# A change to a kernel

A Trainium2 kernel in Tile for eight cores. Each change is traced through the code before it is run; then its result is given, and at the end why.

## The inputs

From the reference program:

~~~python
kernel_name = 'mk_adj_preln_d1_adj_r2_c908dc'
_drawn_inputs = setup_float32
def setup_float32(seed: int=0):
    np.random.seed(seed)
    _w = jnp.asarray
    def _rec_inputs():
        import jax
        import jax.numpy as jnp
        _gk = jax.random.key(0)
        x = -8.776e-05 + 1 * jax.random.normal(jax.random.fold_in(_gk, 1), (10000, 128), jnp.float32)
        _a = jax.random.bernoulli(jax.random.fold_in(_gk, 2), 0.0002, (10000, 10000))
        _a = jnp.logical_or(_a, jnp.eye(10000, dtype=bool))
        _af = _a.astype(jnp.float32)
        _af = _af * jax.random.uniform(jax.random.fold_in(_gk, 3), (10000, 10000), jnp.float32, 0.05, 1)
        adj = _af
        return (x, adj)
    x, adj = _rec_inputs()
    def _L0_gnn_setup():
        import jax, jax.numpy as jnp
        import numpy as np
        N_USER = 10000
        N_ITEM = 10000
        HID = 128
        key = jax.random.key(0)
        k1, k2, k3, k4, k5, k6, k7 = jax.random.split(key, 7)
        scale = 1.0 / np.sqrt(HID)
        return {'user_feat': jax.random.normal(k1, (N_USER, HID), dtype=jnp.float32), 'item_feat': jax.random.normal(k2, (N_ITEM, HID), dtype=jnp.float32), 'adj': jax.random.uniform(k3, (N_USER, N_ITEM), dtype=jnp.float32), 'W_item': jax.random.uniform(k4, (HID, HID), dtype=jnp.float32, minval=-scale, maxval=scale), 'b_item': jax.random.uniform(k5, (HID,), dtype=jnp.float32, minval=-scale, maxval=scale), 'W_user': jax.random.uniform(k6, (HID, HID), dtype=jnp.float32, minval=-scale, maxval=scale), 'b_user': jax.random.uniform(k7, (HID,), dtype=jnp.float32, minval=-scale, maxval=scale)}
    _L0_gnn_all = _L0_gnn_setup()
    _L0_gnn_in = {k: v for k, v in _L0_gnn_all.items() if k in ('item_feat', 'W_item', 'b_item', 'W_user', 'b_user')}
    del _L0_gnn_all
    return {'x': x, 'adj': adj, 'L0_gnn_item_feat': _L0_gnn_in['item_feat'], 'L0_gnn_W_item': _L0_gnn_in['W_item'], 'L0_gnn_b_item': _L0_gnn_in['b_item'], 'L0_gnn_W_user': _L0_gnn_in['W_user'], 'L0_gnn_b_user': _L0_gnn_in['b_user']}
def setup_float32(seed=0):
    import zlib
    import numpy as np
    out = dict(_drawn_inputs(seed))
    spreads = {}
    factors = {}
    for name, (base, spread) in spreads.items():
        noise = np.random.default_rng([zlib.crc32(name.encode()), seed]).standard_normal(out[name].shape)
        drawn = base * np.exp(spread * noise) if base else spread * noise
        out[name] = jnp.asarray(drawn.astype(out[name].dtype))
    for name, factor in factors.items():
        out[name] = (out[name] * factor).astype(out[name].dtype)
    return out
def setup_inputs():
    return {k: jnp.asarray(v).astype(jnp.bfloat16) for k, v in setup_float32(0).items()}
~~~

## The kernel

This version passes the check below.

~~~python
from concourse import bass, mybir, masks
from concourse.libnrt import CoreAddress, get_dma_mask_from_physical
from concourse.replica_groups import logical_to_physical_core_id
BF = mybir.dt.bfloat16
F32 = mybir.dt.float32
U32 = mybir.dt.uint32
AF = mybir.ActivationFunctionType
OP = mybir.AluOpType
E = mybir.EngineType
GROUP = [list(range(8))]
P = 128
R0 = 1152
R = 1264
NT = 10
NNAT = 6
LAST_SPLIT = [(20, 30), (30, 36), (36, 40)]
def input_shard_spec():
    return {"L0_gnn_item_feat": (("core_b", "hbm"), None)}
def peer(arm, rank):
    phys = logical_to_physical_core_id(arm.logical - arm.logical % 8 + rank, arm.node_id_4)
    to = CoreAddress.from_physical(phys)
    same = phys == arm.pa.phys
    return to, (0xFFFF if same else get_dma_mask_from_physical(arm.pa.phys, phys))
def kernel(tc, ins, outs):
    nc = tc.nc
    adj, x, out = ins["adj"], ins["x"], outs[0]
    feat = ins["L0_gnn_item_feat"]
    pid = nc.sync.partition_id()
    with (
        tc.sbuf_pool(name="const", bufs=1) as cp,
        tc.sbuf_pool(name="tr", bufs=6) as trp,
        tc.psum_pool(name="ps", bufs=2) as psp,
        tc.psum_pool(name="pso", bufs=4) as pso,
        tc.manual_schedule(engines={E.SP, E.DVE, E.Activation, E.PE}),
    ):
        fl = cp.tile([P, 10, 2 * P], BF, name="fl")
        wi = cp.tile([P, P], BF, name="wi")
        wu = cp.tile([P, P], BF, name="wu")
        bias = cp.tile([P, P], BF, name="bias")
        bi = cp.tile([P, P], BF, name="bi")
        ident = cp.tile([P, P], BF, name="ident")
        ones = cp.tile([P, P], BF, name="ones")
        eps = cp.tile([P, 1], F32, name="eps")
        xs = cp.tile([P, NT, P], BF, name="xs")
        natl = [cp.tile([P, 4, 64 * (b - a)], BF, name=f"natl{a}") for a, b in LAST_SPLIT]
        nat = [cp.tile([P, 4, 1280], BF, name=f"nat{i}") for i in range(NNAT)]
        nc.scalar.dma_start(out=wi[:], in_=ins["L0_gnn_W_item"][:, :])
        nc.sync.dma_start(out=fl[:, 0:5, :], in_=feat[0:1280, :].rearrange("(q p e) f -> p q (e f)", p=P, e=2))
        nc.sync.dma_start(out=fl[:, 5:9, :], in_=feat[1280:2304, :].rearrange("(q p e) f -> p q (e f)", p=P, e=2))
        masks.make_identity(nc, ident[:])
        nc.vector.memset(eps[:], 1e-5)
        warm = cp.tile([P, 1], F32, name="warm")
        nc.scalar.activation(warm[:], eps[:], AF.Sqrt)
        nc.vector.memset(fl[96:128, 9, :], 0.0)
        nc.vector.memset(bias[:], 0.0)
        nc.vector.memset(ones[:], 0.0)
        nc.vector.memset(ones[0:1, :], 1.0)
        nc.vector.memset(xs[:, 8:10, :], 0.0)
        nc.sync.dma_start(out=fl[0:98, 9, :], in_=feat[2304:2500, :].rearrange("(p e) f -> p (e f)", e=2))
        nc.scalar.dma_start(out=bi[:], in_=ins["L0_gnn_b_item"][:].rearrange("(o f) -> o f", o=1).broadcast_to([P, P]))
        nc.gpsimd.dma_start(out=bias[0:1, :], in_=ins["L0_gnn_b_user"][:].rearrange("(o f) -> o f", o=1))
        nc.gpsimd.dma_start(out=wu[:], in_=ins["L0_gnn_W_user"][:, :])
        pid_a = nc.scalar.partition_id()
        def first_row(eng, p):
            return nc.s_assert_within(eng.snap(R * p - (R - R0) * ((p + 7) // 8)), 0, 10000 - R,
                                      skip_runtime_bounds_check_because="partition_id is in range(8)")
        first, first_a = first_row(nc.sync, pid), first_row(nc.scalar, pid_a)
        def x_load():
            nc.sync.dma_start(out=xs[:, 0:8, :].rearrange("p (s e) f -> p s (e f)", e=2),
                              in_=x[bass.ds(first, 1024), :].rearrange("(s p e) f -> p s (e f)", p=P, e=2))
            nc.sync.dma_start(out=xs[0:120, 8:10, :].rearrange("p e f -> p (e f)"),
                              in_=x[bass.ds(first + 1024, 240), :].rearrange("(p e) f -> p (e f)", e=2))
        for n in natl:
            nc.gpsimd.memset(n[:, 2:4, :], 0.0)
        nc.gpsimd.memset(natl[-1][:, :, 2500 - 64 * LAST_SPLIT[-1][0]:], 0.0)
        for i in range(1, NNAT, 2):
            nc.gpsimd.memset(nat[i][:, :, 1220:1280], 0.0)
        wT = cp.tile([P, 2, P], BF, name="wT")
        pw = psp.tile([P, 4, P], BF, name="ptr")
        nc.tensor.transpose(pw[:, 0, :], wi[:], ident[:])
        nc.scalar.copy(wT[:, 0, :], pw[:, 0, :])
        hl = cp.tile([P, 20, P], BF, name="hl")
        fT = cp.tile([P, 20, P], BF, name="fT")
        flv = fl[:].rearrange("p q (e f) -> p (q e) f", e=2)
        hcopies = []
        pts = {}
        def f_transposes(g):
            pts[g] = psp.tile([P, 4, P], BF, name="ptr")
            for k in range(4):
                nc.tensor.transpose(pts[g][:, k, :], flv[:, 4 * g + k, :], ident[:])
            nc.scalar.copy(fT[:, 4 * g:4 * g + 4, :], pts[g][:])
        f_transposes(0)
        for g in range(5):
            if g < 4:
                f_transposes(g + 1)
            ph = psp.tile([P, 4, P], F32, name="ph")
            for k in range(4):
                u = 4 * g + k
                nc.tensor.matmul(ph[:, k, :], lhsT=fT[:, u, :], rhs=wT[:, 0, :], start=True, stop=True)
            hcopies.append(nc.vector.tensor_tensor(hl[:, 4 * g:4 * g + 4, :], ph[:],
                                                   bi[:].rearrange("p (o f) -> p o f", o=1).broadcast_to([P, 4, P]),
                                                   OP.add))
        hs = [cp.tile([P, 4, 10 * P], BF, name=f"hs{i}") for i in range(2)]
        every = cp.tile([P, 7, 5, 2 * P], BF, name="every")
        osb = cp.tile([P, NT, P], BF, name="osb")
        uT = cp.tile([P, NT, P], BF, name="uT")
        un = cp.tile([P, NT, P], BF, name="un")
        st = cp.tile([P, NT, 6], F32, name="st")
        mv = cp.tile([P, NT, 2], F32, name="mv")
        rstd = cp.tile([P, NT], F32, name="rstd")
        nmr = cp.tile([P, NT], F32, name="nmr")
        def user_branch():
            for t in range(NT):
                nc.vector.bn_stats(st[:, t, :], xs[:, t, :])
            for t in range(NT):
                nc.vector.bn_aggr(mv[:, t, :], st[:, t, :])
            nc.scalar.activation(rstd[:], mv[:, :, 1], AF.Sqrt, bias=eps[:], scale=1.0)
            nc.vector.reciprocal(rstd[:], rstd[:])
            nc.vector.scalar_tensor_tensor(nmr[:], mv[:, :, 0], -1.0, rstd[:], OP.mult, OP.mult)
            for t in range(NT):
                nc.scalar.activation(un[:, t, :], xs[:, t, :], AF.Identity, bias=nmr[:, t:t + 1],
                                     scale=rstd[:, t:t + 1])
        def user_transposes():
            pw = psp.tile([P, 4, P], BF, name="ptr")
            nc.tensor.transpose(pw[:, 0, :], wu[:], ident[:])
            nc.scalar.copy(wT[:, 1, :], pw[:, 0, :])
            for t0 in range(0, NT, 4):
                n = min(4, NT - t0)
                pt = psp.tile([P, 4, P], BF, name="ptr")
                for k in range(n):
                    nc.tensor.transpose(pt[:, k, :], un[:, t0 + k, :], ident[:])
                nc.scalar.activation(uT[:, t0:t0 + n, :], pt[:, 0:n, :], AF.Relu)
        def hblk(q, e):
            o = (2 * (q % 20 // 4) + e) * P
            return hs[q // 20][:, q % 4, o:o + P]
        pos = {}
        gates = {(0, 1, 0): [2], (0, 1, 3): [4]}
        def load(t, hf):
            s, eo = t // 2, t % 2
            n = nat[(2 * t + hf) % NNAT]
            tr = trp.tile([P, 20, 4, 64], BF, name="tr")
            parts = [(20 * hf, 20 * hf + 20, n)]
            if t == NT - 1 and hf == 1:
                parts = [(qa, qb, natl[i]) for i, (qa, qb) in enumerate(LAST_SPLIT)]
            for qa, qb, n in parts:
                w = min(64 * qb, 2500) - 64 * qa
                rows = adj[bass.ds(first + 256 * s, 256 if s < 4 else 240), :]
                rows = rows.rearrange("(m e) (a j) -> e m a j", e=2, a=4)[eo][:, :, 64 * qa:64 * qa + w]
                for bl in range(4 if s < 4 else 3):
                    d = nc.sync.dma_start(out=n[:, bl, 0:w],
                                          in_=rows[32 * bl:32 * bl + 32].rearrange("r a j -> a r j"),
                                          **({"cond": pid > 0} if s == 4 and bl == 2 else {}))
                    for h in gates.get((t, hf, bl), []):
                        tc.add_manual_dep(d.ins, hcopies[h].ins.name,
                                          mybir.DependencyInfo(mybir.DependencyClass.Sync,
                                                               mybir.DependencyReason.DATA))
                if s == 4:
                    rows = adj[bass.ds(first_a + 1024, 240), :].rearrange("(m e) (a j) -> e a m j", e=2, a=4)[eo]
                    for a in range(4):
                        nc.scalar.dma_start(out=n[32 * a:32 * a + 24, 3, 0:w],
                                            in_=rows[a, 96:120, 64 * qa:64 * qa + w], cond=pid_a > 0)
                ql = qa - 20 * hf
                nq = qb - qa
                nc.vector.transpose(
                    tr[:, ql:ql + nq].bitcast(U32).rearrange("p q b r -> p b q r"),
                    n[:, :, 0:64 * nq].bitcast(U32).rearrange("p b (q r) -> p b q r", r=32))
            return tr
        def mms(t, hf, tr):
            if hf == 0:
                pos[t] = pso.tile([P, P], F32, name="po")
            po = pos[t]
            for ql in range(20):
                q = hf * 20 + ql
                trv = tr[:, ql, :, :].rearrange("p b (r e) -> p (b r) e", e=2)
                for e in range(2):
                    nc.tensor.matmul(po[:], lhsT=trv[:, :, e], rhs=hblk(q, e), start=(q == 0 and e == 0), stop=False)
        def umm(t):
            nc.tensor.matmul(pos[t][:], lhsT=uT[:, t, :], rhs=wT[:, 1, :], start=False, stop=False)
            nc.tensor.matmul(pos[t][:], lhsT=ones[:], rhs=bias[:], start=False, stop=True)
        with tc.collective(replica_groups=GROUP, shared_outs=[hs[0][:], hs[1][:], every[:]], sems=7) as cc:
            for hf in range(2):
                for arm in tc.SwitchCoreId([E.Pool], n=128):
                    me = arm.logical % 8
                    k = me % 4
                    xf = []
                    for i in range(4):
                        dsts = []
                        for r in range(me - k, me - k + 4):
                            to, m = peer(arm, r)
                            assert m == 0xFFFF
                            dsts.append(bass.Dst(hs[hf][32 * k:32 * k + 32, i, :], rid=to.rid, pnc=to.pnc,
                                                 write_sem=cc.sems[hf].sem))
                        src = hl[32 * i:32 * i + 32, 10 * hf:10 * hf + 10, :].rearrange("p u f -> p (u f)")
                        xf.append(bass.RemoteDMATransfer(dma_engine_mask=0xF << (4 * i), srcs=[src], dsts=dsts))
                    cc.remote_dma_fused(xf)
            for hf in range(2):
                cc.wait_inc(cc.sems[hf], 64, acquire=[hs[hf][:]])
            def epi(t):
                nc.vector.scalar_tensor_tensor(osb[:, t, :], pos.pop(t)[:], 0.0, xs[:, t, :], OP.max, OP.add)
                s = t // 2
                last = s == 4
                if t % 2 == 0 and not last:
                    return
                t0 = t if last else t - 1
                sem = cc.sems[2 + s]
                r0 = 256 * s
                dst = out[R0:, :].rearrange("(k i) f -> i k f", k=7)[r0:min(r0 + 256, R)]
                own = out[r0:min(r0 + 256, R0), :].rearrange("(p e) f -> p (e f)", e=2)
                for arm in tc.SwitchCoreId([E.Pool], n=128):
                    me = arm.logical % 8
                    if me > 0:
                        to, m = peer(arm, 0)
                        cc.remote_dma(every[:, me - 1, s, P * (t0 % 2):P * (t % 2 + 1)],
                                      osb[:, t0:t + 1, :].rearrange("p e f -> p (e f)"),
                                      remote_sem=sem, pid=to.pnc, routing_id=to.rid, dma_engine_mask=m)
                    elif t % 2 == 1:
                        total = sum(bin(peer(arm, r)[1]).count("1") for r in range(1, 8))
                        if not last:
                            nc.gpsimd.dma_start(out=own, in_=osb[:, t0:t + 1, :].rearrange("p e f -> p (e f)"))
                        cc.wait_inc(sem, total * (2 if last else 1), acquire=[every[:, :, s, :]])
                        if not last:
                            nc.gpsimd.dma_start(out=dst.rearrange("(p e) k f -> p k (e f)", e=2),
                                                in_=every[:, :, s, :])
                if last and t % 2 == 1:
                    for arm in tc.SwitchCoreId([E.SP], n=128):
                        if arm.logical % 8 == 0:
                            nc.sync.dma_start(out=own, in_=osb[0:64, 8:10, :].rearrange("p e f -> p (e f)"))
                            dv = dst.rearrange("(p e) k f -> p k (e f)", e=2)
                            nc.sync.dma_start(out=dv, in_=every[0:120, :, s, :])
            due = {}
            for t in range(NT - 1):
                due.setdefault(2 * t + 2 + max(0, 3 - t), []).append(t)
            trs = [load(0, 0)]
            x_load()
            trs.append(load(0, 1))
            user_branch()
            mms(0, 0, trs[0])
            mms(0, 1, trs[1])
            user_transposes()
            umm(0)
            for i in range(2, 2 * NT):
                tr = load(i // 2, i % 2)
                mms(i // 2, i % 2, tr)
                if i % 2:
                    umm(i // 2)
                for t in due.get(i, []):
                    epi(t)
            epi(NT - 1)
~~~

## The check

Each version is built for the chip and then run in the instruction-level simulator with its race detector on. The run must end, and the outputs must be finite and agree with the reference within bounds. A version can fail by a data race, a semaphore race, a deadlock, NaN or inf, wrong values, a read of memory that it has not written, or a refusal by the build. The simulator fills memory that was never written with NaN and refuses most reads of bytes that still belong to an earlier tile. Tile gives a tile its slot at its first write; tiles of one tag take their slots in the order in which the code first writes them, while other ready work may be reordered; a deadlock over slots is found when the kernel is built.

## Change 1, to the kernel above

~~~diff
--- before.py
+++ after.py
@@ -13,7 +13,7 @@
 R = 1264
 NT = 10
 NNAT = 6
-LAST_SPLIT = [(20, 30), (30, 36), (36, 40)]
+LAST_SPLIT = [(20, 32), (32, 40)]
 def input_shard_spec():
     return {"L0_gnn_item_feat": (("core_b", "hbm"), None)}
 def peer(arm, rank):
@@ -42,7 +42,7 @@
         ones = cp.tile([P, P], BF, name="ones")
         eps = cp.tile([P, 1], F32, name="eps")
         xs = cp.tile([P, NT, P], BF, name="xs")
-        natl = [cp.tile([P, 4, 64 * (b - a)], BF, name=f"natl{a}") for a, b in LAST_SPLIT]
+        natl = [cp.tile([P, 3, 64 * (b - a)], BF, name=f"natl{a}") for a, b in LAST_SPLIT]
         nat = [cp.tile([P, 4, 1280], BF, name=f"nat{i}") for i in range(NNAT)]
         nc.scalar.dma_start(out=wi[:], in_=ins["L0_gnn_W_item"][:, :])
         nc.sync.dma_start(out=fl[:, 0:5, :], in_=feat[0:1280, :].rearrange("(q p e) f -> p q (e f)", p=P, e=2))
@@ -60,18 +60,17 @@
         nc.scalar.dma_start(out=bi[:], in_=ins["L0_gnn_b_item"][:].rearrange("(o f) -> o f", o=1).broadcast_to([P, P]))
         nc.gpsimd.dma_start(out=bias[0:1, :], in_=ins["L0_gnn_b_user"][:].rearrange("(o f) -> o f", o=1))
         nc.gpsimd.dma_start(out=wu[:], in_=ins["L0_gnn_W_user"][:, :])
-        pid_a = nc.scalar.partition_id()
-        def first_row(eng, p):
-            return nc.s_assert_within(eng.snap(R * p - (R - R0) * ((p + 7) // 8)), 0, 10000 - R,
-                                      skip_runtime_bounds_check_because="partition_id is in range(8)")
-        first, first_a = first_row(nc.sync, pid), first_row(nc.scalar, pid_a)
+        first = nc.s_assert_within(nc.sync.snap(R * pid - (R - R0) * ((pid + 7) // 8)), 0, 10000 - R,
+                                   skip_runtime_bounds_check_because="partition_id is in range(8)")
         def x_load():
             nc.sync.dma_start(out=xs[:, 0:8, :].rearrange("p (s e) f -> p s (e f)", e=2),
                               in_=x[bass.ds(first, 1024), :].rearrange("(s p e) f -> p s (e f)", p=P, e=2))
             nc.sync.dma_start(out=xs[0:120, 8:10, :].rearrange("p e f -> p (e f)"),
                               in_=x[bass.ds(first + 1024, 240), :].rearrange("(p e) f -> p (e f)", e=2))
+        nrag = cp.tile([P, 2, 2560], BF, name="nrag")
+        nc.gpsimd.memset(nrag[:].bitcast(U32), 0)
         for n in natl:
-            nc.gpsimd.memset(n[:, 2:4, :], 0.0)
+            nc.gpsimd.memset(n[:, 2, :].bitcast(U32), 0)
         nc.gpsimd.memset(natl[-1][:, :, 2500 - 64 * LAST_SPLIT[-1][0]:], 0.0)
         for i in range(1, NNAT, 2):
             nc.gpsimd.memset(nat[i][:, :, 1220:1280], 0.0)
@@ -134,6 +133,9 @@
             o = (2 * (q % 20 // 4) + e) * P
             return hs[q // 20][:, q % 4, o:o + P]
         pos = {}
+        def dep(later, earlier):
+            tc.add_manual_dep(later.ins, earlier.ins.name,
+                              mybir.DependencyInfo(mybir.DependencyClass.Sync, mybir.DependencyReason.DATA))
         gates = {(0, 1, 0): [2], (0, 1, 3): [4]}
         def load(t, hf):
             s, eo = t // 2, t % 2
@@ -151,20 +153,22 @@
                                           in_=rows[32 * bl:32 * bl + 32].rearrange("r a j -> a r j"),
                                           **({"cond": pid > 0} if s == 4 and bl == 2 else {}))
                     for h in gates.get((t, hf, bl), []):
-                        tc.add_manual_dep(d.ins, hcopies[h].ins.name,
-                                          mybir.DependencyInfo(mybir.DependencyClass.Sync,
-                                                               mybir.DependencyReason.DATA))
-                if s == 4:
-                    rows = adj[bass.ds(first_a + 1024, 240), :].rearrange("(m e) (a j) -> e a m j", e=2, a=4)[eo]
-                    for a in range(4):
-                        nc.scalar.dma_start(out=n[32 * a:32 * a + 24, 3, 0:w],
-                                            in_=rows[a, 96:120, 64 * qa:64 * qa + w], cond=pid_a > 0)
+                        dep(d, hcopies[h])
                 ql = qa - 20 * hf
                 nq = qb - qa
+                nbl = 4 if s < 4 else 3
                 nc.vector.transpose(
-                    tr[:, ql:ql + nq].bitcast(U32).rearrange("p q b r -> p b q r"),
-                    n[:, :, 0:64 * nq].bitcast(U32).rearrange("p b (q r) -> p b q r", r=32))
+                    tr[:, ql:ql + nq, 0:nbl].bitcast(U32).rearrange("p q b r -> p b q r"),
+                    n[:, 0:nbl, 0:64 * nq].bitcast(U32).rearrange("p b (q r) -> p b q r", r=32))
+                if s == 4:
+                    nc.vector.transpose(
+                        tr[:, ql:ql + nq, 3].bitcast(U32),
+                        nrag[:, eo, 64 * qa:64 * qb].bitcast(U32).rearrange("p (q r) -> p q r", r=32))
             return tr
+        def ragged_load():
+            rows = adj[bass.ds(first + 1216, 48), :].rearrange("(m e) (a j) -> a m e j", e=2, a=4)
+            for a in range(4):
+                nc.sync.dma_start(out=nrag[32 * a:32 * a + 24, :, 0:2500], in_=rows[a], cond=pid > 0)
         def mms(t, hf, tr):
             if hf == 0:
                 pos[t] = pso.tile([P, P], F32, name="po")
@@ -239,6 +243,8 @@
             user_transposes()
             umm(0)
             for i in range(2, 2 * NT):
+                if i == 13:
+                    ragged_load()
                 tr = load(i // 2, i % 2)
                 mms(i // 2, i % 2, tr)
                 if i % 2:
~~~

### Trace

1. The hunks, in order.
 - `LAST_SPLIT` becomes two parts, (20,32) and (32,40).
 - `natl` tiles go from four blocks to three, with widths 768 and 512 columns.
 - `first_a`, `pid_a` and `first_row` go; `first` stays, on SP only.
 - New const tile `nrag` is [128, 2, 2560] BF, zeroed on Pool through a U32 view. The `natl` memset covers block 2 only, also as U32.
 - A helper `dep` replaces the inline manual dependency.
 - In `load`, the Activation-queue DMAs into block 3 go. The DVE transpose covers `nbl` blocks, and at s == 4 a second transpose fills `tr[..., 3]` from `nrag`.
 - `ragged_load` issues four SP DMAs into `nrag`, called at i == 13.
 - No PSUM tile, collective semaphore or tag count changes.

2. Do all names still resolve? `pid_a` and `first_a` were used in the deleted Activation DMAs only; the printed text has no other use. `ragged_load` reads `adj`, `first`, `nrag` and `pid`, all defined earlier. `dep` is defined before `load` runs. `first` has the same formula: R=1264, R0=1152, so rank 0 gives 0, rank 1 gives 1264-112=1152, and rank 7 gives 8848-112=8736, which is 10000-R. The asserted range holds.

3. Does `ragged_load` stay in bounds, and do its shapes agree? `adj[bass.ds(first + 1216, 48), :]` ends at 8736+1264=10000 on rank 7. The view "(m e) (a j) -> a m e j" gives m=24, e=2, a=4, j=2500, so `rows[a]` is [24, 2, 2500]. The destination `nrag[32 * a:32 * a + 24, :, 0:2500]` is [24, 2, 2500], with partitions in dim 0 only. Last trip a=3: partitions 96 to 119. The shapes match, and only HBM and SBUF are touched.

4. Are these the same rows as before? The removed code took m=96..119 with e=eo from first+1024: row 1024+2·(96+m')+eo = 1216+2m'+eo. The new code puts row 1216+2m'+e at partition 32a+m', plane e, column j of quarter a. The main blocks use partition 32a+r through "r a j -> a r j", the same layout. Reading plane `eo` at `64 * qa:64 * qb` therefore supplies the old bytes of block 3.

5. Is every byte of `nrag` written before it is read? The whole tile is zeroed first. The DMA leaves partitions 32a+24..32a+31 and columns 2500..2559 at zero. The last read, q to 40, ends at column 2560, inside the tile. On rank 0 the DMA is skipped by `cond=pid > 0` and zeros are read. No NaN can come from here, and the columns past 2500 multiply by zero as the padded memsets arranged before.

6. `natl`: what writes each block?
 - Part 0, w = min(2048,2500)-1280 = 768: blocks 0 and 1 are loaded in full; block 2 is zeroed and then conditionally loaded.
 - Part 1, w = 2500-2048 = 452: columns 452..511 come from `natl[-1][:, :, 2500 - 64 * LAST_SPLIT[-1][0]:]`, over all three blocks.
 - The read is `n[:, 0:nbl, 0:64 * nq]` with nbl=3 and nq=12 or 8, exactly the tile.
 Block index 3 is no longer named for a `natl` tile: the DMA loop is `range(4 if s < 4 else 3)` and parts use `natl` only at t=9. Everything read has a writer.

7. `nat` tiles at s == 4: i=16 uses nat[4], i=17 nat[5], i=18 nat[0]. Rank 0 skips block 2 and so transposes older finite adjacency, loaded at i=10, 11 and 12. It feeds output rows past R0: rank 0 has 1152-1024=128 valid rows, 64 per parity, which is blocks 0 and 1. `own` stores `osb[0:64, 8:10, :]`, so stale rows never leave. For i=17 columns 1220..1279 were zeroed in odd tiles (nat[5]).

8. Does `tr` get complete coverage? For s < 4, one transpose covers blocks 0..3. For t=8 hf=0: the first writes `tr[:, 0:20, 0:3]`, the second `tr[:, 0:20, 3]`. For t=9 hf=1: ql=0, nq=12, then ql=12, nq=8; together 20. The matmul's `tr[:, ql, :, :]` reads all four blocks, all freshly written. Both writers are DVE, on disjoint bytes, and Tile makes the matmul wait on them.

9. Are the new operands legal? The first transpose is [P,3,nq,32] on both sides; the second is [P,nq,32] against [P,nq,32]. All are U32 in SBUF, every block is 32 wide, and starts are multiples of 4 bytes: plane offset 5120, block offset 384, columns at multiples of 128 bytes. The bitcast of `tr[:, ql:ql + nq, 0:nbl]` meets an outer dimension that is not packed (192 of 256 elements), where the earlier views were packed. Its last dimension is 64 contiguous BF values, so halving it is well defined. The Trainium skill does not say what a view change demands of an outer dimension that is not packed; nothing printed shows a refusal. The U32 memsets run on Pool over 2560, 384 and 256 words, all in SBUF.

10. Does space still fit? Bytes per partition: fl 5120, six small matrices 1536, xs 2560, natl 6144×(768+512)/1024 = 7680, nat 61440, nrag 10240, wT 512, hl and fT 10240, hs 20480, every 17920, osb, uT and un 7680, statistics and scalars about 550 padded, tr 61440. Total about 207,400. The Trainium skill's SBUF page gives about 208 KiB usable, leaving about 5 KB. It fits.

11. Ordering of `nrag`: can the SP DMA race the Pool memset, or DVE read early? All three accesses name the same tile, so Tile emits the waits: DMA after memset, the transpose at i=16 and later after the four DMAs. `nrag` is written once, so no reuse hazard follows; eo=1 at i=18 reads the same landed data.

12. Could the SP queue now stall forever? `ragged_load` at i=13 has one data wait, for a Pool memset that has no inputs and precedes the collective in the code. SP's later loads wait on DVE transposes as before. DVE at i=16 waits for SP work issued three loads earlier. No cycle forms. The removed Activation DMAs carried waits on `n` reuse only; nothing now writes block 3 at s == 4, so no access lost its guard. Gates use the same class, reason and instruction pair through `dep`.

13. Weighing. The riskiest new access is the second transpose, reading `nrag` plane `eo` into `tr[..., 3]`. `nc.gpsimd.memset(nrag[:].bitcast(U32), 0)` covers its unwritten bytes, and the tile dependency on `ragged_load` orders it. Residual doubt lies in the unpacked bitcast and the modest space margin. No fault was found; the forecast is that the version passes.

Verdict before the run: it passes the check (chance of passing: 87 in 100).

### Result

The version passed the check.

## Why change 1 passed

A near version deadlocked:

~~~text
concourse.bass_interp.DeadlockException: Deadlock detected!
Tile nat3_124 (needed by I-152, InstMemset from kernel.py::76) is waiting for a slot of tag 'nat3' (without tag= or offset=, a tile's tag is its name) of pool 'const' (bufs=1); all of that tag's slots are held by nat3_146.
If the tiles on a line above must be live at the same time, raise bufs= for their tag or give some of them another tag.
Core 0, ins I-691, InstDMACopy from kernel.py::152 deadlocked waiting for instruction I-690, InstDMACopy from kernel.py::152 to start in instruction I-691
[cut]
~~~

From that version to this one:

~~~diff
--- before.py
+++ after.py
@@ -68,6 +68,6 @@
             nc.sync.dma_start(out=xs[0:120, 8:10, :].rearrange("p e f -> p (e f)"),
                               in_=x[bass.ds(first + 1024, 240), :].rearrange("(p e) f -> p (e f)", e=2))
-        nat3 = cp.tile([P, 2, 2560], BF, name="nat3")
-        nc.gpsimd.memset(nat3[:].bitcast(U32), 0)
+        nrag = cp.tile([P, 2, 2560], BF, name="nrag")
+        nc.gpsimd.memset(nrag[:].bitcast(U32), 0)
         for n in natl:
             nc.gpsimd.memset(n[:, 2, :].bitcast(U32), 0)
@@ -164,10 +164,10 @@
                     nc.vector.transpose(
                         tr[:, ql:ql + nq, 3].bitcast(U32),
-                        nat3[:, eo, 64 * qa:64 * qb].bitcast(U32).rearrange("p (q r) -> p q r", r=32))
+                        nrag[:, eo, 64 * qa:64 * qb].bitcast(U32).rearrange("p (q r) -> p q r", r=32))
             return tr
         def ragged_load():
             rows = adj[bass.ds(first + 1216, 48), :].rearrange("(m e) (a j) -> a m e j", e=2, a=4)
             for a in range(4):
-                nc.sync.dma_start(out=nat3[32 * a:32 * a + 24, :, 0:2500], in_=rows[a], cond=pid > 0)
+                nc.sync.dma_start(out=nrag[32 * a:32 * a + 24, :, 0:2500], in_=rows[a], cond=pid > 0)
         def mms(t, hf, tr):
             if hf == 0:
~~~

The easiest place to break was the tag that the new tile takes. Per the message, without `tag=` or `offset=` a tile's tag is its name, and `const` has `bufs=1`, so here the two tiles of one name share one slot. The kernel's own `name=f"nat{i}"` already yields `nat3` for i=3.

In the near version, `cp.tile([P, 2, 2560], BF, name="nat3")` repeats that name. Its zeroing memset is coded before the `nat[i]` memsets, so by first-write order it takes the slot, as `nat3_146`. The waiting `nat3_124` is then `nat[3]`: memset I-152 comes from kernel.py::76, which by the hunk headers is the `nat[i]` memset. The holder frees the slot only after its last `nrag`-style transpose at t=9. The loads into `nat[3]` at i=3, 9 and 15 must come before that, because their own transposes precede it on DVE, which `tc.manual_schedule` also keeps in written order. This is a cycle: those loads, like the `nat[3]` memset, wait for the slot, and the slot's last reader comes after those loads. In the message I-691 waits for I-690 to start; both come from kernel.py::152, which by the hunk headers is the adjacency `dma_start` in `load`.

`nrag = cp.tile([P, 2, 2560], BF, name="nrag")` gives the tile its own tag and slot, and the other names (`natl20`, `natl32`, `nat0` to `nat5`) collide with nothing. The near version has no program, so nothing reaches a chip; this pass settles nothing about one.

The trace in hindsight. The forecast was right. No step compared the new name with `name=f"nat{i}"`; step 12's "No cycle forms" held, but it looked at DMA waits and not at slots, where the near version failed. Steps 3 to 8 closed the values and coverage.

Step 11: "`nrag` is written once" is false; it gets one memset and four conditional DMAs, five writes in the code.

Step 4: "supplies the old bytes of block 3" is too wide; it holds for the 24 loaded partitions of each quarter. In a `nat` tile the other eight partitions, and on rank 0 the whole block, held older adjacency where `nrag` holds zeros; the output rows that they feed are never stored.

Step 12: "carried waits on `n` reuse only" is false; the DMAs into `natl` also followed `nc.gpsimd.memset(n[:, 2:4, :], 0.0)`.

The numbers in steps 2 to 10 recount correctly, with about 207,400 bytes and about 5 KB left. The result settles the doubts of steps 9 and 10 for the checker: the unpacked bitcast and the space both built.

To carry over. When a change adds a tile to a `bufs=1` pool, compare its name with every name in that pool, including those an f-string loop generates. Without `tag=` or `offset=`, a repeated name in such a pool shares one slot unless `bufs=` is raised for its tag, and the later first write waits for the earlier tile's last use, read or write.
